# A change to a kernel

A Trainium2 kernel in raw Bass. Each change is traced through the code before it is run; then its result is given, and at the end why.

## The inputs

From the reference program:

~~~python
kernel_name = 'mk_gnn_preln_d2_gnn_r32_a1e572'
~~~

The reference program's inputs, by name, type and shape:

~~~text
x: float32 [3125, 128]
src: int32 [50000]
dst: int32 [50000]
edge_attr_16: float32 [50000, 16]
L0_gnn_W1: float32 [128, 128]
L0_gnn_b1: float32 [128]
L0_gnn_W2: float32 [128, 128]
L0_gnn_b2: float32 [128]
L1_gnn_weights: float32 [5, 128, 256]
L1_gnn_atts: float32 [5, 2, 256]
L1_gnn_biases: float32 [5, 128]
L1_gnn_edge_ws: float32 [5, 256, 16]
L1_gnn_edge_bs: float32 [5, 256]
~~~

## The kernel

This version passes the check below. Parts that the changes do not touch are left out, as marked.

~~~python
from contextlib import ExitStack
import concourse.bass as bass
from concourse import mybir
ALU = mybir.AluOpType
ACT = mybir.ActivationFunctionType
F32 = mybir.dt.float32
BF16 = mybir.dt.bfloat16
I32 = mybir.dt.int32
AX = mybir.AxisListType.X
P = 128
N = 3125
D = 128
E = 50000
H = 2
LAYERS = 5
FA = 16
NT = -(-N // P)
NP = NT * P
K = 28
TILES = 392
REAL = -(-E // P)
GRP = 4
WIN = 24
ROW = D + H
REG = 3
HF = H * FA
EC = HF + 2 * H
BIG = 1e30
LAST_BASE = NP - WIN
# ... lines 30 to 37 stand in the diff
TC = [sum(CH[:c]) for c in range(NC + 1)]
GROUPS = [(c, t, min(GRP, TC[c + 1] - t)) for c in range(NC) for t in range(TC[c], TC[c + 1], GRP)]
G = len(GROUPS)
GC = [[g for g in range(G) if GROUPS[g][0] == c] for c in range(NC)]
# ... lines 42 to 55 left out
    return max(0, len(GC[c]) - 3)
# ... lines 57 to 63 stand in the diff
        def sb(name, shape, dt=F32):
            return ctx.enter_context(nc.sbuf_tensor(name, shape, dt))
        def sem(name):
            return ctx.enter_context(nc.semaphore(name))
# ... lines 68 to 73 stand in the diff
        x_pj = x.rearrange("(j p) f -> p j f", p=P)
# ... lines 75 to 78 left out
        onehot = sb("onehot", [P, TILES, WIN])
        S = sb("S", [P, NT, H * D])
        est = sb("est", [P, 2, K, EC])
        at = sb("at", [P, NAT, K, FA])
        ai_win = sb("ai_win", [P, K, H, WIN])
        prod = sb("prod", [P, H * K * FA])
        pw = sb("pw", [P, 3, GRP, H, WIN])
        start_add = sb("start_add", [H * K, NC, P], BF16)
        end_add = sb("end_add", [H * K, NC, P], BF16)
        srci = sb("srci", [P, TILES], I32)
        bases = sb("bases", [1, TILES], I32)
        row_start = sb("row_start", [1, TILES], BF16)
        row_endR = sb("row_endR", [1, TILES], BF16)
        last_col = sb("last_col", [P, TILES], BF16)
# ... lines 93 to 101 left out
        sel = sb("sel", [1, H, P])
        identf = sb("identf", [P, P])
        ones = sb("ones", [P, P])
# ... lines 105 to 109 left out
        V4 = sb("V4", [P, LAYERS, 4])
# ... lines 111 to 113 left out
        noedge = sb("noedge", [P, NT])
        norm_dst = sb("norm_dst", [P, NT])
# ... lines 116 to 120 left out
        stat = sb("stat", [P, 6])
        mv = sb("mv", [P, 4])
        eps = sb("eps", [P, 1])
        xt = ring[:, 0:NT, :]
# ... lines 125 to 131 stand in the diff
        rowsf = ring[:, :, :].rearrange("p a b -> p (a b)")
        Sf = S[:, :, :].rearrange("p j f -> p (j f)")
        cut = [0]
        def part(base, n, dt=F32):
            words = n if dt != BF16 else (n + 1) // 2
            v = base[:, cut[0]:cut[0] + words]
            cut[0] += words
            return v if dt == F32 else v.bitcast(dt)[:, 0:n]
        key_i = part(accf, TILES, I32)
        lo_i = part(accf, TILES, I32)
# ... lines 142 to 160 stand in the diff
        h0 = part(accf, D)
# ... lines 162 to 197 stand in the diff
        def grp_sum(g, k):
            return bank[g % 3][:, k * REG * WIN:(k + 1) * REG * WIN]
        loaded = sem("loaded")
        loaded_rows = sem("loaded_rows")
# ... lines 202 to 218 stand in the diff
        acc_clean = sem("acc_clean")
# ... lines 220 to 271 left out
        s_ps = sem("s_ps")
# ... lines 273 to 281 stand in the diff
                     (WTs.rearrange("p l h f -> p (l h f)"), weightsT),
                     (attTs.rearrange("p l q -> p (l q)"), attT),
                     (ewo.rearrange("p l h k -> p (l h k)"), edge_woT)]
        N_LOADS = 16 * len(PRE_LOADS)
# ... lines 286 to 300 stand in the diff
                sp.dma_start(ebl[:, :], edge_b[layer:layer + 1, :].broadcast_to((P, H * D))).then_inc(lay_w, 16)
                sp.dma_start(biasl[:, :], biases[layer:layer + 1, :].broadcast_to((P, D))).then_inc(lay_w, 16)
                for q in range(4):
                    sp.dma_start(vrow[:, q, :], v_dram[4 * layer + q:4 * layer + q + 1, :].broadcast_to((P, D)))\
                        .then_inc(lay_w, 16)
            def edge_weights(layer):
                sp.dma_start(El[:, :], edge_w[layer * P:(layer + 1) * P, :]).then_inc(lay_e, 16)
                sp.dma_start(Bl, edge_bias[layer * EC:(layer + 1) * EC, :]).then_inc(lay_e, 16)
# ... lines 309 to 326 left out
            for layer in range(LAYERS):
# ... lines 328 to 334 left out
                for c in range(NC):
# ... lines 336 to 339 left out
                    if c == 2:
# ... lines 341 to 343 left out
                        if layer < LAYERS - 1:
                            sp.wait_ge(s_sb, NT * (layer + 1))
                            sp.wait_ge(dotted, DOTS * (layer + 1))
                            node_weights(layer + 1)
            sp.wait_ge(sums, LAYERS * G)
            sp.wait_ge(xmid_w, 16)
            sp.dma_start(xmid, x_mid_pj).then_inc(xmid_in, 16)
            for j in range(NT):
                n = P if j < NT - 1 else N - (NT - 1) * P
                sp.wait_ge(row_done, j + 1)
                sp.dma_start(out[j * P:j * P + n, :], xt[0:n, j, 0:D]).then_inc(out_w, 16)
# ... lines 355 to 366 stand in the diff
                    pool.wait_ge(gcn_sums, (t - RING) // GRP + 1)
# ... lines 368 to 376 left out
            for layer in range(LAYERS):
# ... lines 378 to 390 left out
                for j in range(NT + 3):
                    if j < NT:
                        pool.wait_ge(u_sb, NT * layer + j + 1)
                        nc.gpsimd.tensor_tensor(S[:, j, 0:D], S[:, j, 0:D], S[:, j, D:2 * D], ALU.add)\
                            .then_inc(self_sb, 1)
                    if j >= 3 and layer < LAYERS - 1:
# ... lines 397 to 419 stand in the diff
            act.wait_ge(xmid_w, 16)
            for j in range(NT):
                nc.scalar.activation(xt[:, j, 0:D], xt[:, j, 0:D], ACT.Relu, scale=sc[:, 2, 0, j:j + 1],
                                     bias=sc[:, 3, 0, j:j + 1]).then_inc(h_sb, 1)
            def windows(layer, c):
# ... lines 425 to 427 left out
                for g in GC[c]:
                    _, t, n = GROUPS[g]
                    _, base = nc.values_load_multi_w_load_instructions(
# ... lines 431 to 446 left out
            for layer in range(LAYERS):
# ... lines 448 to 471 left out
                for j in range(NT):
                    if layer < LAYERS - 1:
                        act.wait_ge(y_sb, NT * (layer + 1) + j + 1)
                        nc.scalar.activation(xt[:, j, 0:D], y[:, j % 2, :], ACT.Relu).then_inc(h_sb, 1)
                    if j + 3 < NT:
# ... lines 477 to 549 stand in the diff
                    pe.wait_ge(gcn_in[c % NGATH], 16 * K * (c // NGATH + 1))
# ... lines 551 to 554 left out
                for k in range(GRP):
                    t = g * GRP + k
                    ins = nc.tensor.matmul(grp_sum(g, k)[:, 0:WIN], ring[:, slot(t), 0:D], onehot[:, t, :],
# ... lines 558 to 618 left out
            for layer in range(LAYERS):
# ... lines 620 to 669 left out
                for j in range(NT):
# ... lines 671 to 677 left out
                    for h in range(H):
                        ins = nc.tensor.matmul(yb[:, h * D:(h + 1) * D], acc[:, h, jb],
                                               Wl[:, layer % 2, h * D:(h + 1) * D], start=False, stop=h == H - 1,
                                               skip_group_check=True)
                    ins.then_inc(y_ps, 1)
        @block.vector
        def _(v):
            steps = [0]
            def mark(ins):
                steps[0] += 1
                ins.then_inc(step, 1)
                return steps[0]
            def link(ins):
                v.wait_ge(step, mark(ins))
            def unlink():
                v.sem_clear(step)
# ... lines 694 to 850 stand in the diff
            v.wait_ge(acc_clean, 1)
            v.wait_ge(vT_ps, 1)
            V.tensor_copy(hT[0:LAYERS * 4, 0, :], bank[3][0:LAYERS * 4, 0:P]).then_inc(vT_sb, 1)
            def window_bases(t, n):
                _, base = nc.values_load_multi_w_load_instructions(
# ... lines 856 to 858 left out
            for g in range(GCN_G):
                base = window_bases(g * GRP, GRP)
# ... lines 861 to 1004 left out
            for layer in range(LAYERS):
# ... lines 1006 to 1080 left out
                for j in range(NT):
# ... lines 1082 to 1091 left out
                    v.wait_ge(step, half)
                    ins = V.scalar_tensor_tensor(out=yj, in0=yb[:, D:2 * D], scalar=c1[:, 1, j:j + 1],
                                                 in1=yj, op0=ALU.mult, op1=ALU.add).then_inc(y_sb, 1)
                    if not final and j >= 1:
                        dot(layer + 1, j - 1, 1, 1, xt[:, j - 1, D + 1:D + 2])
                    if final:
                        v.wait_ge(y_sb, n + j + 1)
                        V.tensor_tensor(xt[:, j, 0:D], yj, xmid[:, j, :], ALU.add).then_inc(row_done, 1)
                if not final:
# ... lines 1101 to 1107 stand in the diff
           L1_gnn_biases, L1_gnn_edge_ws, L1_gnn_edge_bs):
# ... lines 1109 to 1111 left out
    x, src, dst, ea = (np.asarray(a) for a in (x, src, dst, edge_attr_16))
    w, att, eb = (np.asarray(a) for a in (L1_gnn_weights, L1_gnn_atts, L1_gnn_edge_bs))
    ew, bi = np.asarray(L1_gnn_edge_ws), np.asarray(L1_gnn_biases)
    slots = TILES * P
    def padded(a, n, fill):
        return np.concatenate([a, np.full((n - a.shape[0],) + a.shape[1:], fill, a.dtype)])
    def columns(a):
        a = a.reshape((TILES, P) + a.shape[1:])
        return np.ascontiguousarray(np.swapaxes(a, 0, 1)).reshape(P, -1)
# ... lines 1121 to 1125 left out
    for h in range(H):
        cols = slice(h * D, (h + 1) * D)
        edge_rows[:, h * FA:(h + 1) * FA, cols] = ew.transpose(0, 2, 1)[:, :, cols]
        edge_rows[:, HF + h, cols] = eb[:, cols]
        bias_rows[:, HF + h, cols] = bi
# ... lines 1131 to 1137 stand in the diff
        W1=np.asarray(L0_gnn_W1), b1=np.asarray(L0_gnn_b1), W2=np.asarray(L0_gnn_W2), b2=np.asarray(L0_gnn_b2),
        weights=w.reshape(LAYERS * D, H * D),
        weightsT=w.reshape(LAYERS, D, H, D).transpose(3, 0, 2, 1).reshape(D, -1),
# ... lines 1141 to 1156 left out
~~~

## The check

Each version is built for the chip and then run in the instruction-level simulator with its race detector on. The run must end, and the outputs must be finite and agree with the reference within bounds. A version can fail by a data race, a semaphore race, a deadlock, NaN or inf, wrong values, a read of memory that it has not written, or a refusal by the build. The simulator fills memory that was never written with NaN and refuses most reads of bytes that still belong to an earlier tile. The race detector takes semaphore waits and drains, with what follows from them, as order. Queue order serves between TensorE's matmuls and transposes, except in the row-tile case below; on another engine it does not order a compute instruction's write after an earlier compute instruction's read, whatever the distance. It also counts as data races, when nothing orders them, two engines on one PSUM bank and 32-partition quadrant, reads included; two matmuls from different row tiles of one tiling mode into one bank and quadrant; and two Pool instructions in which different Q7 cores both read or both write the same 16 partitions, the cores being counted from each operand's start partition. A wait on an engine's compute instruction covers its earlier compute instructions. Most reads of SBUF or PSUM bytes last written under another tensor's name are refused, padding included.

## Change 1, to the kernel above

~~~diff
--- before.py
+++ after.py
@@ -30,8 +30,8 @@
 SLOPE = 0.2
 LN_EPS = 1e-5
 SM_EPS = 1e-16
-PG = 7
-NPG = TILES // PG
+PC = 28
+NPC = TILES // PC
 PAD_DST = 8191
 CH = [K] * 13 + [16, 11]
 NC = len(CH)
@@ -57,7 +57,7 @@
 def in_class(c, layer):
     per = sum(CH[k] for k in range(c % NGATH, NC, NGATH))
     return layer * per + sum(CH[k] for k in range(c % NGATH, c + 1, NGATH))
-def program(nc, x, src_rows, src_key, dst_col, dst_next_col, dst_flat, dst_first, dst_before,
+def program(nc, x, src_rows, src_key, src_flat, dst_col, dst_next_col, dst_flat, dst_first, dst_before,
             attr, W1, b1, W2, b2,
             weights, weightsT, attT, edge_w, edge_b, edge_woT, biases, edge_bias, out):
     with ExitStack() as ctx:
@@ -68,6 +68,7 @@
         table = nc.dram_tensor("table", (NP, ROW), F32, kind="Internal").ap()
         x_mid = nc.dram_tensor("x_mid", (NP, D), F32, kind="Internal").ap()
         ai_dram = nc.dram_tensor("ai_dram", (H * NT, P), F32, kind="Internal").ap()
+        lo_dram = nc.dram_tensor("lo_dram", (P, TILES), BF16, kind="Internal").ap()
         v_dram = nc.dram_tensor("v_dram", (LAYERS * 4, D), F32, kind="Internal").ap()
         table_pj = table.rearrange("(j p) f -> p j f", p=P)
         x_mid_pj = x_mid.rearrange("(j p) f -> p j f", p=P)
@@ -125,7 +126,6 @@
         xmid = ring[:, NT:2 * NT, 0:D]
         Bl = y[0:EC, :, :].rearrange("p b f -> p (b f)")
         aiT = fwd[0:H * NT, :]
-        identb = prod[:, 0:P // 2].bitcast(BF16)
         dump = prod[:, :].rearrange("p (b f) -> p b f", f=D)
         accf = acc[:, :, :].rearrange("p r n -> p (r n)")
         aif = ai_rows[:, :, :].rearrange("p r n -> p (r n)")
@@ -142,19 +142,24 @@
         hi_i = part(accf, TILES, I32)
         dstc_i = part(accf, TILES, I32)
         dstn_i = part(accf, TILES, I32)
+        flat_i = part(accf, TILES, I32)
         dst_f = part(accf, TILES)
         dstn_f = part(accf, TILES)
-        deg_e = part(accf, TILES)
         n_e = part(accf, TILES)
         r_e = part(accf, TILES)
+        rowb = part(accf, TILES)
         row0_i = part(accf, TILES + 1, I32)
         row1_i = part(accf, TILES + 1, I32)
         row0_f = part(accf, TILES + 1)
         row1_f = part(accf, TILES + 1)
         WTs = part(accf, LAYERS * H * P).rearrange("p (l h f) -> p l h f", l=LAYERS, h=H)
+        lof = part(accf, TILES, BF16)
+        hi_d = part(accf, TILES, BF16)
         norm_src = part(accf, NT)
+        n_rest = part(accf, NT)
         s_deg = part(accf, 4 * NT)
         s_nd = part(accf, NT)
+        e_rest = part(accf, PC)
         w1s = part(accf, D)
         b1s = part(accf, D)
         gs = part(accf, D)
@@ -162,36 +167,36 @@
         h0T = part(accf, 1)
         h0b = part(accf, P)
         xrow = part(accf, D)
-        attb = part(accf, P)
+        iota_f = part(accf, WIN)
+        iota_b = part(accf, P, BF16)
         ewo = part(accf, LAYERS * H * (FA + 1)).rearrange("p (l h k) -> p l h k", l=LAYERS, h=H)
         attTs = part(accf, LAYERS * 4).rearrange("p (l q) -> p l q", l=LAYERS)
         assert cut[0] <= REG * NP
         cut[0] = 0
-        oh_lo = part(rowsf, 2 * PG * P, BF16).rearrange("p (b t l) -> p b t l", b=2, t=PG)
-        oh_loT = part(rowsf, 2 * PG * P, BF16).rearrange("p (b t l) -> p b t l", b=2, t=PG)
-        wparts = part(rowsf, 2 * PG * 4 * NT, BF16).rearrange("p (b t q h) -> p b t q h", b=2, t=PG, q=4)
-        picked = part(rowsf, PG * NT).rearrange("p (t h) -> p t h", t=PG)
-        parts4 = part(rowsf, TILES * 4, BF16).rearrange("p (t q) -> p t q", q=4)
-        lo_s = part(rowsf, TILES + PG, BF16)
-        hi_s = part(rowsf, TILES, BF16)
-        lo_d = part(rowsf, TILES, BF16)
-        hi_d = part(rowsf, TILES, BF16)
-        degp = part(rowsf, 2 * NT, BF16).rearrange("p (q h) -> p q h", q=2)
-        deg_i = part(rowsf, 3 * NT, I32).rearrange("p (q h) -> p q h", q=3)
-        iota_i = part(rowsf, P, I32)
-        iota_b = part(rowsf, P, BF16)
-        zeros_b = part(rowsf, P, BF16)
+        oh_lo = part(rowsf, 2 * P * PC, BF16).rearrange("p (b l t) -> p b l t", b=2, l=P)
+        oh_hi = part(rowsf, 2 * NT * PC, BF16).rearrange("p (b h t) -> p b h t", b=2, h=NT)
+        wparts = part(rowsf, 2 * 4 * NT * PC, BF16).rearrange("p (b q h t) -> p b q h t", b=2, q=4, h=NT)
+        parts = part(rowsf, 2 * 4 * PC, BF16).rearrange("p (b q t) -> p b q t", b=2, q=4)
+        hi_mask = part(rowsf, NT * PC, BF16).rearrange("p (h t) -> p h t", h=NT)
+        n_parts = part(rowsf, 3 * NT, BF16).rearrange("p (q h) -> p q h", q=3)
         assert cut[0] <= RING * ROW
         cut[0] = 0
-        rcur = part(aif, NC * P, I32).rearrange("p (c e) -> p c e", e=P)
-        rprev = part(aif, NC * P, I32).rearrange("p (c e) -> p c e", e=P)
-        rnext = part(aif, NC * P, I32).rearrange("p (c e) -> p c e", e=P)
+        lob = part(aif, 3 * PC * P, BF16).rearrange("p (b e) -> p b e", b=3)
+        picked = part(aif, PC * NT).rearrange("p (t h) -> p t h", t=PC)
+        iota_i = part(aif, P, I32)
+        iotap_i = part(aif, 1, I32)
+        iota_p = part(aif, 1)
         assert cut[0] <= H * NP
         cut[0] = 0
-        oh_hi_s = part(aif, TILES * NT, BF16).rearrange("p (t h) -> p t h", h=NT)
-        cut[0] = 0
-        oh_hi_d = part(Sf, TILES * NT, BF16).rearrange("p (t h) -> p t h", h=NT)
+        rcur = part(Sf, NC * P, I32).rearrange("p (c e) -> p c e", e=P)
+        rprev = part(Sf, NC * P, I32).rearrange("p (c e) -> p c e", e=P)
+        rnext = part(Sf, NC * P, I32).rearrange("p (c e) -> p c e", e=P)
+        lo_s = part(Sf, TILES, BF16)
+        hi_s = part(Sf, TILES, BF16)
+        lo_d = part(Sf, TILES, BF16)
         assert cut[0] <= NT * H * D
+        estf = est[:, :, :, :].rearrange("p b k e -> p (b k e)")
+        iota_rep = estf[:, 0:P * PC // 2].bitcast(BF16).rearrange("p (l t) -> p l t", l=P)
         w2s = ai_win[:, :, :, :].rearrange("p k h w -> p (k h w)")[:, 0:D]
         b2s = ai_win[:, :, :, :].rearrange("p k h w -> p (k h w)")[:, D:2 * D]
         bank = [ctx.enter_context(nc.psum_tensor(f"bank{i}", [P, 512], F32)) for i in range(8)]
@@ -202,17 +207,41 @@
         made = sem("made")
         step = sem("step")
         added = sem("added")
-        passed = {e: sem(f"passed_{e}") for e in ("dve", "act", "pe", "pool", "sp")}
-        att_spread = sem("att_spread")
+        key_in = sem("key_in")
+        flat_in = sem("flat_in")
+        row_in = sem("row_in")
+        dst_in = sem("dst_in")
+        pool_step = sem("pool_step")
+        lo_sb = sem("lo_sb")
+        lo_w = sem("lo_w")
+        lob_in = [sem(f"lob_in{i}") for i in range(3)]
         oh_ready = sem("oh_ready")
-        oh_used = sem("oh_used")
-        ohT_ps = sem("ohT_ps")
-        ohT_sb = sem("ohT_sb")
+        hist_used = sem("hist_used")
+        row0_sb = sem("row0_sb")
+        rowb_ps = sem("rowb_ps")
+        rowb_sb = sem("rowb_sb")
+        att_ps = sem("att_ps")
+        cnt_max = sem("cnt_max")
+        cnt_sqrt = sem("cnt_sqrt")
+        n_ready = sem("n_ready")
+        ohT_ready = sem("ohT_ready")
         look_ps = sem("look_ps")
         look_used = sem("look_used")
-        dve_pre = sem("dve_pre")
-        pe_pre = sem("pe_pre")
-        act_pre = sem("act_pre")
+        w_ready = sem("w_ready")
+        w_used = sem("w_used")
+        deg_max = sem("deg_max")
+        deg_sqrt = sem("deg_sqrt")
+        var_sb = sem("var_sb")
+        var_sqrt = sem("var_sqrt")
+        h0_sb = sem("h0_sb")
+        h0T_ps = sem("h0T_ps")
+        h0b_sb = sem("h0b_sb")
+        gs_ps = sem("gs_ps")
+        V4_sb = sem("V4_sb")
+        pre_y = sem("pre_y")
+        rows_sb = sem("rows_sb")
+        onehot_done = sem("onehot_done")
+        flags_done = sem("flags_done")
         gcn_in = [sem(f"gcn_in{i}") for i in range(NGATH)]
         gcn_sums = sem("gcn_sums")
         gcn_added = sem("gcn_added")
@@ -273,9 +302,7 @@
         s_sb = sem("s_sb")
         out_w = sem("out_w")
         block = ctx.enter_context(nc.Block())
-        PRE_LOADS = [(srci[:, :], src_rows), (key_i, src_key), (dstc_i, dst_col), (dstn_i, dst_next_col),
-                     (row0_i[0:1, :], dst_first),
-                     (row1_i[0:1, :], dst_before),
+        PRE_LOADS = [(srci[:, :], src_rows),
                      (w1s, W1), (b1s, b1.rearrange("(o d) -> o d", o=1).broadcast_to((P, D))),
                      (w2s, W2), (b2s, b2.rearrange("(o d) -> o d", o=1).broadcast_to((P, D))),
                      (xrow[0:1, :], x[0:1, :]),
@@ -286,15 +313,33 @@
         ROW_BLOCKS = [(0, 13, K), (13, 14, CH[13]), (14, 15, CH[14])]
         @block.sync
         def _(sp):
+            sp.dma_start(key_i, src_key).then_inc(key_in, 16)
+            sp.dma_start(flat_i, src_flat).then_inc(flat_in, 16)
+            sp.dma_start(row0_i[0:1, :], dst_first).then_inc(row_in, 16)
+            sp.dma_start(row1_i[0:1, :], dst_before).then_inc(row_in, 16)
+            sp.dma_start(dstc_i, dst_col).then_inc(dst_in, 16)
+            sp.dma_start(dstn_i, dst_next_col).then_inc(dst_in, 16)
             for dst, s in PRE_LOADS:
                 sp.dma_start(dst, s).then_inc(loaded, 16)
+            lo_flat = lo_dram.rearrange("(o p) t -> o (p t)", o=1)
+            def lo_chunk(n):
+                c = n % NPC
+                sp.dma_start(lob[:, n % 3, :], lo_flat[:, c * PC * P:(c + 1) * PC * P].broadcast_to((P, PC * P)))\
+                    .then_inc(lob_in[n % 3], 16)
+            sp.wait_ge(lo_sb, 1)
+            sp.dma_start(lo_dram, lof).then_inc(lo_w, 16)
             for hh in range(H):
                 for dst, off in ((rcur, 1), (rprev, 0), (rnext, 2)):
                     for ca, cb, k in ROW_BLOCKS:
                         v = dst_flat[0, off + TC[ca] * P:off + TC[cb] * P].rearrange("(c r e) -> r c e", r=k, e=P)
                         sp.dma_start(dst[hh * k:(hh + 1) * k, ca:cb, :], v).then_inc(loaded_rows, 16)
+            sp.wait_ge(lo_w, 16)
+            for c in range(NPC):
+                if c >= 3:
+                    sp.wait_ge(look_ps, c - 2)
+                lo_chunk(c)
             for j in range(NT):
-                sp.wait_ge(act_pre, 5 + j)
+                sp.wait_ge(rows_sb, j + 1)
                 sp.dma_start(table_pj[:, j, :], xt[:, j, :]).then_inc(table_w, 16)
             def node_weights(layer):
                 sp.dma_start(Wl[:, layer % 2, :], weights[layer * P:(layer + 1) * P, :]).then_inc(lay_w, 16)
@@ -355,12 +400,45 @@
             sp.wait_ge(out_w, 16 * NT)
         @block.gpsimd
         def _(pool):
-            nc.gpsimd.memset(ones[:, :], 1.0).then_inc(made, 1)
-            nc.gpsimd.memset(identf[:, :], 0.0).then_inc(made, 1)
-            nc.gpsimd.iota(iota_i, [[1, P]], base=0, channel_multiplier=0).then_inc(made, 1)
-            pool.wait_ge(made, 3)
-            nc.gpsimd.affine_select(out=identf[:, :], in_=identf[:, :], compare_op=ALU.not_equal, fill=1.0,
-                                    base=0, pattern=[[-1, P]], channel_multiplier=1).then_inc(made, 1)
+            psteps = [0]
+            def plink(ins):
+                psteps[0] += 1
+                ins.then_inc(pool_step, 1)
+                pool.wait_ge(pool_step, psteps[0])
+            GP = nc.gpsimd
+            GP.iota(iota_i, [[1, P]], base=0, channel_multiplier=0).then_inc(made, 1)
+            GP.iota(iotap_i, [[0, 1]], base=0, channel_multiplier=1).then_inc(made, 1)
+            GP.memset(ones[:, :], 1.0).then_inc(made, 1)
+            GP.memset(identf[:, :], 0.0).then_inc(made, 1)
+            pool.wait_ge(made, 4)
+            GP.affine_select(out=identf[:, :], in_=identf[:, :], compare_op=ALU.not_equal, fill=1.0,
+                             base=0, pattern=[[-1, P]], channel_multiplier=1).then_inc(made, 1)
+            plink(GP.tensor_copy(iota_f, iota_i[:, 0:WIN]))
+            pool.wait_ge(dst_in, 32)
+            plink(GP.tensor_copy(dst_f, dstc_i))
+            plink(GP.tensor_copy(dstn_f, dstn_i))
+            plink(GP.tensor_tensor(dstn_f, dst_f, dstn_f, ALU.subtract))
+            plink(GP.tensor_scalar(dstn_f, dstn_f, 0.0, None, ALU.is_equal))
+            plink(GP.tensor_scalar(last_col[:, :], dstn_f, -1.0, 1.0, ALU.mult, ALU.add))
+            pool.wait_ge(rowb_sb, 1)
+            plink(GP.tensor_tensor(r_e, dst_f, rowb, ALU.subtract))
+            plink(GP.tensor_tensor(onehot[:, :, :], r_e.unsqueeze(2).broadcast_to((P, TILES, WIN)),
+                                   iota_f.unsqueeze(1).broadcast_to((P, TILES, WIN)), ALU.subtract))
+            GP.tensor_scalar(onehot[:, :, :], onehot[:, :, :], 0.0, None, ALU.is_equal).then_inc(onehot_done, 1)
+            plink(GP.memset(sel[:, :, :], 0.0))
+            for h in range(H):
+                GP.memset(sel[:, h, h * FA:(h + 1) * FA], 1.0)
+                plink(GP.memset(sel[:, h, HF + h:HF + h + 1], 1.0))
+            pool.wait_ge(loaded_rows, 16 * 6 * len(ROW_BLOCKS))
+            for other, flags in ((rprev, start_add), (rnext, end_add)):
+                for ca, cb, k in ROW_BLOCKS:
+                    r, cs = slice(0, H * k), slice(ca, cb)
+                    fl = flags[r, cs, :]
+                    plink(GP.tensor_tensor(other[r, cs, :], rcur[r, cs, :], other[r, cs, :], ALU.subtract))
+                    plink(GP.tensor_scalar(fl if flags is start_add else flags[r, cs, ::-1], other[r, cs, :], 0.0, None,
+                                           ALU.is_equal))
+                    plink(GP.tensor_scalar(fl, fl, BIG, -BIG, ALU.mult, ALU.add))
+            pool.sem_inc(flags_done, 1)
             pool.wait_ge(table_w, 16 * NT)
             for t in range(TILES):
                 if t >= RING and t % GRP == 0:
@@ -397,23 +475,18 @@
                         clear_tile(NT * (layer + 1), j - 3)
         @block.scalar
         def _(act):
-            with act.Fori(0, NPG // 2) as i:
-                for b in range(2):
-                    g = 2 * i + b
-                    act.wait_ge(ohT_ps, g + 1)
-                    act.wait_ge(look_used, g + 1)
-                    nc.scalar.copy(oh_loT[:, b, :, :].rearrange("p t l -> p (t l)"),
-                                   bank[4 + b][:, 0:PG * P // 2].bitcast(BF16)).then_inc(ohT_sb, 1)
-            act.wait_ge(dve_pre, 4)
-            nc.scalar.activation(n_e, n_e, ACT.Sqrt).then_inc(act_pre, 1)
-            act.wait_ge(dve_pre, 6)
-            nc.scalar.activation(s_deg[:, 3 * NT:4 * NT], s_deg[:, 3 * NT:4 * NT], ACT.Sqrt).then_inc(act_pre, 1)
-            nc.scalar.activation(norm_src, norm_src, ACT.Sqrt).then_inc(act_pre, 1)
-            nc.scalar.activation(mv[0:1, 2:3], mv[0:1, 1:2], ACT.Sqrt, bias=eps[0:1, :]).then_inc(act_pre, 1)
+            act.wait_ge(rowb_ps, 1)
+            nc.scalar.copy(rowb, bank[7][:, 0:TILES]).then_inc(rowb_sb, 1)
+            act.wait_ge(cnt_max, 1)
+            nc.scalar.activation(norm_src, norm_src, ACT.Sqrt).then_inc(cnt_sqrt, 1)
+            act.wait_ge(var_sb, 1)
+            nc.scalar.activation(mv[0:1, 2:3], mv[0:1, 1:2], ACT.Sqrt, bias=eps[0:1, :]).then_inc(var_sqrt, 1)
+            act.wait_ge(deg_max, 1)
+            nc.scalar.activation(s_deg[:, 3 * NT:4 * NT], s_deg[:, 3 * NT:4 * NT], ACT.Sqrt).then_inc(deg_sqrt, 1)
             for j in range(NT):
-                act.wait_ge(dve_pre, 11 + j)
+                act.wait_ge(pre_y, j + 1)
                 nc.scalar.activation(xt[:, j, 0:D], y[:, j % 2, :], ACT.Relu,
-                                     scale=norm_src[:, j:j + 1]).then_inc(act_pre, 1)
+                                     scale=norm_src[:, j:j + 1]).then_inc(rows_sb, 1)
             act.wait_ge(ln_stat, 1)
             nc.scalar.activation(sc[:, 1, 0, :], sc[:, 0, 1, :], ACT.Sqrt, bias=eps[:, :]).then_inc(ln_std, 1)
             act.wait_ge(ln_coef, 1)
@@ -477,73 +550,67 @@
                         self_scale(layer, j + 3)
         @block.tensor
         def _(pe):
-            pe.wait_ge(made, 4)
+            def hist_chunk(c):
+                pe.wait_ge(oh_ready, 2 * (c + 1))
+                for k in range(PC):
+                    ins = nc.tensor.matmul(bank[k % 4][:, 0:NT], oh_lo[:, c % 2, :, k], oh_hi[:, c % 2, :, k],
+                                           start=c == 0 and k < 4, stop=c == NPC - 1 and k >= PC - 4,
+                                           skip_group_check=True)
+                ins.then_inc(hist_used, 1)
+            def look_chunk(c):
+                pe.wait_ge(ohT_ready, c + 1)
+                if c >= 2:
+                    pe.wait_ge(look_used, c - 1)
+                for k in range(PC):
+                    b, o = 4 + 2 * (c % 2) + k // (PC // 2), k % (PC // 2) * NT
+                    for q in range(3):
+                        ins = nc.tensor.matmul(bank[b][:, o:o + NT], lob[:, c % 3, k * P:(k + 1) * P],
+                                               n_parts[:, q, :], start=q == 0, stop=q == 2)
+                ins.then_inc(look_ps, 1)
+            def node_chunk(c):
+                pe.wait_ge(w_ready, c + 1)
+                for k in range(PC):
+                    ins = nc.tensor.matmul(bank[k % 4][:, 0:4 * NT].rearrange("p (q h) -> p q h", q=4),
+                                           oh_lo[:, c % 2, :, k], wparts[:, c % 2, :, :, k],
+                                           start=c == 0 and k < 4, stop=c == NPC - 1 and k >= PC - 4,
+                                           skip_group_check=True)
+                ins.then_inc(w_used, 1)
+            pe.wait_ge(made, 5)
+            hist_chunk(0)
+            hist_chunk(1)
+            pe.wait_ge(row0_sb, 1)
+            nc.tensor.matmul(bank[7][:, 0:TILES], ones[0:1, :], row0_f[0:1, 0:TILES], start=True, stop=True)\
+                .then_inc(rowb_ps, 1)
+            for c in range(2, NPC):
+                hist_chunk(c)
             pe.wait_ge(loaded, N_LOADS)
-            pe.wait_ge(dve_pre, 1)
             for l in range(LAYERS):
                 for h in range(H):
-                    nc.tensor.matmul(bank[0][:, (l * H + h) * 2:(l * H + h) * 2 + 2], WTs[:, l, h, :],
-                                     attTs[:, l, 2 * h:2 * h + 2], start=True, stop=True)
-            nc.tensor.matmul(bank[1][:, 0:TILES], ones[0:1, :], row0_f[0:1, 0:TILES], start=True, stop=True)\
-                .then_inc(pe_pre, 1)
-            for l in range(LAYERS):
-                for h in range(H):
-                    n = l * H + h
-                    pe.wait_ge(att_spread, n + 1)
-                    nc.tensor.matmul(bank[2][:, n * (FA + 1):(n + 1) * (FA + 1)], attb, ewo[:, l, h, :],
-                                     start=True, stop=True).then_inc(pe_pre, 1)
-            pe.wait_ge(dve_pre, 2)
-            nc.tensor.matmul(bank[3][:, 0:NT], zeros_b, zeros_b[:, 0:NT],
-                             start=True, stop=False, skip_group_check=True)
-            with pe.Fori(0, NPG // 2) as i:
-                for b in range(2):
-                    g = 2 * i + b
-                    pe.wait_ge(oh_ready, g + 1)
-                    pe.sem_inc(passed["pe"], 1)
-                    for k in range(PG):
-                        ins = nc.tensor.matmul(bank[3][:, 0:NT], oh_lo[:, b, k, :],
-                                               oh_hi_s[:, bass.ds(g * PG + k, 1), :].rearrange("p a h -> p (a h)"),
-                                               start=False, stop=False, skip_group_check=True)
-                    ins.then_inc(oh_used, 1)
-            pe.wait_ge(dve_pre, 3)
-            def look(i, b):
-                g = 2 * i + b
-                pe.wait_ge(oh_ready, NPG + g + 1)
-                pe.wait_ge(look_used, g + 1)
-                pe.sem_inc(passed["pe"], 1)
-                for k in range(PG):
-                    ins = nc.tensor.transpose(bank[4 + b][:, k * P // 2:(k + 1) * P // 2].bitcast(BF16),
-                                              oh_lo[:, b, k, :], identb[:, :])
-                ins.then_inc(ohT_ps, 1)
-                pe.wait_ge(ohT_sb, g + 1)
-                pe.sem_inc(passed["pe"], 1)
-                for k in range(PG):
-                    for q in range(2):
-                        ins = nc.tensor.matmul(bank[6 + b][:, k * NT:(k + 1) * NT], oh_loT[:, b, k, :],
-                                               degp[:, q, :], start=q == 0, stop=q == 1)
-                ins.then_inc(look_ps, 1)
-            with pe.Fori(0, NPG // 2) as i:
-                for b in range(2):
-                    look(i, b)
-            pe.wait_ge(dve_pre, 5)
-            nc.tensor.matmul(bank[0][:, 0:4 * NT], zeros_b, zeros_b[:, 0:4 * NT], start=True, stop=False, skip_group_check=True)
-            with pe.Fori(0, NPG // 2) as i:
-                for b in range(2):
-                    g = 2 * i + b
-                    pe.wait_ge(oh_ready, 2 * NPG + 1 + g + 1)
-                    pe.sem_inc(passed["pe"], 1)
-                    for k in range(PG):
-                        ins = nc.tensor.matmul(bank[0][:, 0:4 * NT], oh_lo[:, b, k, :],
-                                               wparts[:, b, k, :, :].rearrange("p q h -> p (q h)"),
-                                               start=False, stop=False, skip_group_check=True)
-                    ins.then_inc(oh_used, 1)
-            pe.wait_ge(dve_pre, 8)
-            nc.tensor.matmul(bank[4][:, 0:1], h0[0:1, :], ones[0:1, 0:1], start=True, stop=True).then_inc(pe_pre, 1)
-            pe.wait_ge(dve_pre, 9)
-            nc.tensor.matmul(bank[5][:, 0:D], h0b, w1s, start=True, stop=True).then_inc(pe_pre, 1)
-            pe.sem_clear(passed["pe"])
+                    o = (l * H + h) * 2
+                    nc.tensor.matmul(bank[4][:, o:o + 2], WTs[:, l, h, :], attTs[:, l, 2 * h:2 * h + 2],
+                                     start=True, stop=True)
+                    n = 128 + (l * H + h) * (FA + 1)
+                    ins = nc.tensor.matmul(bank[4][:, n:n + FA + 1],
+                                           attTs[:, l, 2 * h + 1:2 * h + 2].broadcast_to((P, P)),
+                                           ewo[:, l, h, :], start=True, stop=True)
+            ins.then_inc(att_ps, 1)
+            pe.wait_ge(h0_sb, 1)
+            nc.tensor.matmul(bank[5][:, 0:1], h0[0:1, :], ones[0:1, 0:1], start=True, stop=True).then_inc(h0T_ps, 1)
+            pe.wait_ge(h0b_sb, 1)
+            nc.tensor.matmul(bank[5][:, 128:128 + D], h0b, w1s, start=True, stop=True).then_inc(gs_ps, 1)
+            pe.wait_ge(n_ready, 1)
+            pe.wait_ge(V4_sb, 1)
+            look_chunk(0)
+            pe.wait_ge(rowb_sb, 1)
+            look_chunk(1)
+            for c in range(NPC):
+                node_chunk(c)
+                if c + 2 < NPC:
+                    look_chunk(c + 2)
+            pe.wait_ge(deg_max, 1)
             nc.tensor.transpose(bank[3][0:LAYERS * 4, 0:P], V4[:, :, :].rearrange("p l q -> p (l q)"),
                                 identf[:, :]).then_inc(vT_ps, 1)
+            pe.wait_ge(onehot_done, 1)
             for g in range(GCN_G):
                 if g % (K // GRP) == 0:
                     c = g // (K // GRP)
@@ -694,157 +761,140 @@
                 steps[0] = 0
             V = nc.vector
             V.memset(eps[:, :], LN_EPS)
-            link(V.memset(zeros_b, 0.0))
-            v.wait_ge(loaded, N_LOADS)
-            v.wait_ge(made, 4)
-            link(V.tensor_copy(row0_f[0:1, :], row0_i[0:1, :]))
-            link(V.tensor_copy(row1_f[0:1, :], row1_i[0:1, :]))
-            link(V.tensor_copy(identb[:, :], identf[:, :]))
-            v.sem_inc(dve_pre, 1)
-            for n in range(LAYERS * H):
-                l, h = divmod(n, H)
-                if n:
-                    v.wait_ge(pe_pre, n + 1)
-                link(V.tensor_scalar(attb, ones[:, :], attTs[:, l, 2 * h + 1:2 * h + 2], None, ALU.mult))
-                v.sem_inc(att_spread, 1)
-            link(V.tensor_scalar(bases[0:1, :], row0_f[0:1, 0:TILES], float(LAST_BASE), None, ALU.min))
-            link(V.tensor_tensor(r_e[0:1, :], row1_f[0:1, 0:TILES], row1_f[0:1, 1:TILES + 1], ALU.not_equal))
-            link(V.tensor_scalar(row_start[0:1, :], r_e[0:1, :], -BIG, None, ALU.mult))
-            link(V.tensor_tensor(r_e[0:1, :], row0_f[0:1, 0:TILES], row0_f[0:1, 1:TILES + 1], ALU.not_equal))
-            link(V.tensor_scalar(row_endR[0:1, ::-1], r_e[0:1, :], -BIG, None, ALU.mult))
-            link(V.memset(sel[:, :, :], 0.0))
-            for h in range(H):
-                V.memset(sel[:, h, h * FA:(h + 1) * FA], 1.0)
-                link(V.memset(sel[:, h, HF + h:HF + h + 1], 1.0))
-            v.wait_ge(loaded_rows, 16 * 6 * len(ROW_BLOCKS))
-            for other, flags in ((rprev, start_add), (rnext, end_add)):
-                for ca, cb, k in ROW_BLOCKS:
-                    r, cs = slice(0, H * k), slice(ca, cb)
-                    link(V.tensor_tensor(flags[r, cs, :] if flags is start_add else flags[r, cs, ::-1],
-                                         rcur[r, cs, :], other[r, cs, :], ALU.not_equal))
-                    link(V.tensor_scalar(flags[r, cs, :], flags[r, cs, :], -BIG, None, ALU.mult))
-            v.wait_ge(pe_pre, 1 + LAYERS * H)
-            link(V.tensor_copy(dst_f, dstc_i))
-            link(V.tensor_copy(dstn_f, dstn_i))
-            link(V.tensor_tensor(last_col[:, :], dst_f, dstn_f, ALU.not_equal))
-            link(V.tensor_tensor(r_e, dst_f, bank[1][:, 0:TILES], ALU.subtract))
-            link(V.tensor_copy(dstn_f[:, 0:P], iota_i))
-            link(V.tensor_copy(iota_b, dstn_f[:, 0:P]))
-            link(V.tensor_tensor(onehot[:, :, :], r_e.unsqueeze(2).broadcast_to((P, TILES, WIN)),
-                                 dstn_f[:, 0:WIN].unsqueeze(1).broadcast_to((P, TILES, WIN)), ALU.is_equal))
-            link(V.tensor_copy(V4[:, :, :].rearrange("p l q -> p (l q)"), bank[0][:, 0:LAYERS * 4]))
+            v.wait_ge(made, 2)
+            link(V.tensor_copy(iota_b, iota_i))
+            link(V.tensor_copy(iota_rep, iota_b.unsqueeze(2).broadcast_to((P, P, PC))))
+            link(V.tensor_copy(iota_p, iotap_i))
+            def split_key(key, lo, hi):
+                V.tensor_scalar(lo_i, key, P - 1, None, ALU.bitwise_and)
+                link(V.tensor_scalar(hi_i, key, 7, None, ALU.arith_shift_right))
+                V.tensor_copy(lo, lo_i)
+                link(V.tensor_copy(hi, hi_i))
+            def one_hots(c, n, lo, hi):
+                cs = slice(c * PC, (c + 1) * PC)
+                V.tensor_tensor(oh_lo[:, n % 2, :, :], lo[:, cs].unsqueeze(1).broadcast_to((P, P, PC)),
+                                iota_rep, ALU.is_equal).then_inc(oh_ready, 1)
+                V.tensor_tensor(oh_hi[:, n % 2, :, :], hi[:, cs].unsqueeze(1).broadcast_to((P, NT, PC)),
+                                iota_rep[:, 0:NT, :], ALU.is_equal).then_inc(oh_ready, 1)
+            v.wait_ge(key_in, 16)
+            split_key(key_i, lo_s, hi_s)
+            for c in range(NPC):
+                if c >= 2:
+                    v.wait_ge(hist_used, c - 1)
+                one_hots(c, c, lo_s, hi_s)
+                if c == 0:
+                    v.wait_ge(flat_in, 16)
+                    link(V.tensor_scalar(flat_i, flat_i, P - 1, None, ALU.bitwise_and))
+                    V.tensor_copy(lof, flat_i).then_inc(lo_sb, 1)
+                    v.wait_ge(row_in, 32)
+                    V.tensor_copy(row0_f[0:1, :], row0_i[0:1, :]).then_inc(row0_sb, 1)
+                    link(V.tensor_copy(row1_f[0:1, :], row1_i[0:1, :]))
+                if c == 2:
+                    v.wait_ge(dst_in, 32)
+                    split_key(dstc_i, lo_d, hi_d)
+                if c == 3:
+                    v.wait_ge(loaded, N_LOADS)
+                    link(V.bn_stats(stat[0:1, :], xrow[0:1, :]))
+                    link(V.bn_aggr(mv[0:1, 0:2], stat[0:1, :]))
+                    v.sem_inc(var_sb, 1)
+                if c == 4:
+                    v.wait_ge(row0_sb, 1)
+                    link(V.tensor_scalar(bases[0:1, :], row0_f[0:1, 0:TILES], float(LAST_BASE), None, ALU.min))
+                    for dst, a in ((row_start[0:1, :], row1_f), (row_endR[0:1, ::-1], row0_f)):
+                        link(V.tensor_tensor(n_e[0:1, :], a[0:1, 0:TILES], a[0:1, 1:TILES + 1], ALU.not_equal))
+                        link(V.tensor_scalar(dst, n_e[0:1, :], -BIG, None, ALU.mult))
+                if c == 5:
+                    v.wait_ge(var_sqrt, 1)
+                    link(V.reciprocal(mv[0:1, 3:4], mv[0:1, 2:3]))
+                    link(V.tensor_scalar(h0[0:1, :], xrow[0:1, :], mv[0:1, 0:1], mv[0:1, 3:4], ALU.subtract, ALU.mult))
+                    link(V.tensor_scalar(h0[0:1, :], h0[0:1, :], 0.0, None, ALU.max))
+                    v.sem_inc(h0_sb, 1)
+            def transposed_one_hot(n):
+                v.wait_ge(lob_in[n % 3], 16 * (n // 3 + 1))
+                V.tensor_scalar(lob[:, n % 3, :], lob[:, n % 3, :], iota_p, None, ALU.is_equal).then_inc(ohT_ready, 1)
+            v.wait_ge(hist_used, NPC)
+            link(V.tensor_copy(norm_src, bank[0][:, 0:NT]))
+            for i in range(1, 4):
+                link(V.tensor_tensor(norm_src, norm_src, bank[i][:, 0:NT], ALU.add))
+            link(V.tensor_scalar(norm_src, norm_src, 1.0, None, ALU.max))
+            v.sem_inc(cnt_max, 1)
+            transposed_one_hot(0)
+            one_hots(0, NPC, lo_d, hi_d)
+            v.wait_ge(cnt_sqrt, 1)
+            link(V.reciprocal(norm_src, norm_src))
+            link(V.tensor_copy(n_parts[:, 0, :], norm_src))
+            link(V.tensor_tensor(n_rest, norm_src, n_parts[:, 0, :], ALU.subtract))
+            link(V.tensor_copy(n_parts[:, 1, :], n_rest))
+            link(V.tensor_tensor(n_rest, n_rest, n_parts[:, 1, :], ALU.subtract))
+            link(V.tensor_copy(n_parts[:, 2, :], n_rest))
+            v.sem_inc(n_ready, 1)
+            V.memset(parts[:, 0, 3, :], 1.0)
+            V.memset(parts[:, 1, 3, :], 1.0)
+            transposed_one_hot(1)
+            v.wait_ge(att_ps, 1)
+            link(V.tensor_copy(V4[:, :, :].rearrange("p l q -> p (l q)"), bank[4][:, 0:LAYERS * 4]))
             link(V.tensor_copy(v17[:, :, :, :].rearrange("p l h k -> p (l h k)"),
-                               bank[2][:, 0:LAYERS * H * (FA + 1)]))
-            for key, lo, hi, oh in ((key_i, lo_s, hi_s, oh_hi_s), (dstc_i, lo_d, hi_d, oh_hi_d)):
-                link(V.tensor_scalar(lo_i, key, P - 1, None, ALU.bitwise_and))
-                link(V.tensor_scalar(hi_i, key, 7, None, ALU.arith_shift_right))
-                link(V.tensor_copy(lo[:, 0:TILES], lo_i))
-                link(V.tensor_copy(hi, hi_i))
-                link(V.tensor_tensor(oh, hi.unsqueeze(2).broadcast_to((P, TILES, NT)),
-                                     iota_b[:, 0:NT].unsqueeze(1).broadcast_to((P, TILES, NT)), ALU.is_equal))
-            link(V.memset(lo_s[:, TILES:TILES + PG], 0.0))
-            v.sem_inc(dve_pre, 1)
-            v.sem_inc(look_used, 2)
-            unlink()
-            def lo_onehot(b, g, lo):
-                link(V.tensor_tensor(oh_lo[:, b, :, :],
-                                     lo[:, bass.ds(g * PG, PG)].unsqueeze(2).broadcast_to((P, PG, P)),
-                                     iota_b.unsqueeze(1).broadcast_to((P, PG, P)), ALU.is_equal))
-            PE_A = 1 + LAYERS * H
-            v.sem_inc(oh_used, 2)
-            with v.Fori(0, NPG // 2) as i:
-                for b in range(2):
-                    g = 2 * i + b
-                    unlink()
-                    v.wait_ge(oh_used, g + 1)
-                    v.sem_inc(passed["dve"], 1)
-                    lo_onehot(b, g, lo_s)
-                    v.sem_inc(oh_ready, 1)
-            v.wait_ge(oh_used, NPG + 2)
-            unlink()
-            link(V.tensor_copy(norm_src, bank[3][:, 0:NT]))
-            link(V.tensor_copy(deg_i[:, 0, :], norm_src))
-            link(V.tensor_scalar(deg_i[:, 1, :], deg_i[:, 0, :], 255, None, ALU.bitwise_and))
-            link(V.tensor_tensor(deg_i[:, 2, :], deg_i[:, 0, :], deg_i[:, 1, :], ALU.subtract))
-            link(V.tensor_copy(degp[:, 0, :], deg_i[:, 1, :]))
-            link(V.tensor_copy(degp[:, 1, :], deg_i[:, 2, :]))
-            link(V.tensor_scalar(norm_src, norm_src, 1.0, None, ALU.max))
-            v.sem_inc(dve_pre, 1)
-            unlink()
-            lo_onehot(0, 0, lo_s)
-            v.sem_inc(oh_ready, 1)
-            with v.Fori(0, NPG // 2) as i:
-                for b in range(2):
-                    g = 2 * i + b
-                    unlink()
-                    lo_onehot(1 - b, g + 1, lo_s)
-                    v.sem_inc(oh_ready, 1)
-                    v.wait_ge(look_ps, g + 1)
-                    v.sem_inc(passed["dve"], 1)
-                    link(V.tensor_tensor(picked, bank[6 + b][:, 0:PG * NT].rearrange("p (t h) -> p t h", t=PG),
-                                         oh_hi_s[:, bass.ds(g * PG, PG), :], ALU.mult))
-                    link(V.tensor_reduce(deg_e[:, bass.ds(g * PG, PG)], picked, AX, ALU.add))
-                    v.sem_inc(look_used, 1)
-            unlink()
-            link(V.tensor_scalar(n_e, deg_e, 1.0, None, ALU.max))
-            v.sem_inc(dve_pre, 1)
-            v.wait_ge(act_pre, 1)
-            link(V.reciprocal(n_e, n_e))
-            link(V.tensor_copy(parts4[:, :, 0], n_e))
-            link(V.tensor_tensor(n_e, n_e, parts4[:, :, 0], ALU.subtract))
-            link(V.tensor_copy(parts4[:, :, 1], n_e))
-            link(V.tensor_tensor(n_e, n_e, parts4[:, :, 1], ALU.subtract))
-            link(V.tensor_copy(parts4[:, :, 2], n_e))
-            link(V.memset(parts4[:, :, 3], 1.0))
-            v.sem_inc(dve_pre, 1)
-            unlink()
-            with v.Fori(0, NPG // 2) as i:
-                for b in range(2):
-                    g = 2 * i + b
-                    unlink()
-                    v.wait_ge(oh_used, NPG + g + 1)
-                    v.sem_inc(passed["dve"], 1)
-                    lo_onehot(b, g, lo_d)
-                    link(V.tensor_tensor(
-                        wparts[:, b, :, :, :],
-                        oh_hi_d[:, bass.ds(g * PG, PG), :].unsqueeze(2).broadcast_to((P, PG, 4, NT)),
-                        parts4[:, bass.ds(g * PG, PG), :].unsqueeze(3).broadcast_to((P, PG, 4, NT)), ALU.mult))
-                    v.sem_inc(oh_ready, 1)
-            v.wait_ge(oh_used, 2 * NPG + 2)
-            unlink()
+                               bank[4][:, 128:128 + LAYERS * H * (FA + 1)]))
+            v.wait_ge(h0T_ps, 1)
+            link(V.tensor_copy(h0T, bank[5][:, 0:1]))
+            v.wait_ge(made, 5)
+            link(V.tensor_scalar(h0b, ones[:, :], h0T, None, ALU.mult))
+            v.sem_inc(h0b_sb, 1)
+            v.wait_ge(gs_ps, 1)
+            link(V.tensor_copy(gs, bank[5][:, 128:128 + D]))
+            v.sem_inc(V4_sb, 1)
+            def pick(n, out):
+                half, c = PC // 2, n % NPC
+                link(V.tensor_tensor(hi_mask, hi_s[:, c * PC:(c + 1) * PC].unsqueeze(1).broadcast_to((P, NT, PC)),
+                                     iota_rep[:, 0:NT, :], ALU.is_equal))
+                v.wait_ge(look_ps, n + 1)
+                for i in range(2):
+                    ins = V.tensor_tensor(picked[:, i * half:(i + 1) * half, :],
+                                          bank[4 + 2 * (n % 2) + i][:, 0:half * NT].rearrange("p (t h) -> p t h", t=half),
+                                          hi_mask[:, :, i * half:(i + 1) * half].rearrange("p h t -> p t h"), ALU.mult)
+                link(ins)
+                link(V.tensor_reduce(out[:, c * PC:(c + 1) * PC], picked, AX, ALU.add))
+                v.sem_inc(look_used, 1)
+            for c in range(NPC):
+                pick(c, n_e)
+                b, ne = c % 2, n_e[:, c * PC:(c + 1) * PC]
+                if c >= 2:
+                    v.wait_ge(w_used, c - 1)
+                link(V.tensor_copy(parts[:, b, 0, :], ne))
+                link(V.tensor_tensor(e_rest, ne, parts[:, b, 0, :], ALU.subtract))
+                link(V.tensor_copy(parts[:, b, 1, :], e_rest))
+                link(V.tensor_tensor(e_rest, e_rest, parts[:, b, 1, :], ALU.subtract))
+                link(V.tensor_copy(parts[:, b, 2, :], e_rest))
+                v.wait_ge(oh_ready, 2 * (NPC + c + 1))
+                V.tensor_tensor(wparts[:, b, :, :, :], oh_hi[:, b, :, :].unsqueeze(1).broadcast_to((P, 4, NT, PC)),
+                                parts[:, b, :, :].unsqueeze(2).broadcast_to((P, 4, NT, PC)), ALU.mult).then_inc(w_ready, 1)
+                if c + 2 < NPC:
+                    transposed_one_hot(c + 2)
+                if c + 1 < NPC:
+                    if c >= 1:
+                        v.wait_ge(w_used, c)
+                    one_hots(c + 1, NPC + c + 1, lo_d, hi_d)
+            v.wait_ge(w_used, NPC)
             link(V.tensor_copy(s_deg, bank[0][:, 0:4 * NT]))
+            for i in range(1, 4):
+                link(V.tensor_tensor(s_deg, s_deg, bank[i][:, 0:4 * NT], ALU.add))
+            link(V.tensor_scalar(noedge[:, :], s_deg[:, 3 * NT:4 * NT], 0.0, -BIG, ALU.is_equal, ALU.mult))
+            link(V.tensor_scalar(s_deg[:, 3 * NT:4 * NT], s_deg[:, 3 * NT:4 * NT], 1.0, None, ALU.max))
+            v.sem_inc(deg_max, 1)
             link(V.tensor_tensor(s_deg[:, NT:2 * NT], s_deg[:, NT:2 * NT], s_deg[:, 2 * NT:3 * NT], ALU.add))
             link(V.tensor_tensor(s_nd, s_deg[:, 0:NT], s_deg[:, NT:2 * NT], ALU.add))
-            link(V.tensor_scalar(noedge[:, :], s_deg[:, 3 * NT:4 * NT], 0.0, -BIG, ALU.is_equal, ALU.mult))
-            link(V.tensor_copy(norm_dst[:, :], s_deg[:, 3 * NT:4 * NT]))
-            link(V.tensor_scalar(s_deg[:, 3 * NT:4 * NT], s_deg[:, 3 * NT:4 * NT], 1.0, None, ALU.max))
-            link(V.bn_stats(stat[0:1, :], xrow[0:1, :]))
-            link(V.bn_aggr(mv[0:1, 0:2], stat[0:1, :]))
-            v.sem_inc(dve_pre, 1)
-            v.wait_ge(act_pre, 4)
+            link(V.memset(xt[:, :, D:ROW], 0.0))
+            v.wait_ge(deg_sqrt, 1)
             link(V.reciprocal(norm_dst[:, :], s_deg[:, 3 * NT:4 * NT]))
-            link(V.reciprocal(norm_src, norm_src))
             link(V.tensor_tensor(s_nd, s_nd, norm_dst[:, :], ALU.mult))
-            v.sem_inc(dve_pre, 1)
-            link(V.reciprocal(mv[0:1, 3:4], mv[0:1, 2:3]))
-            link(V.tensor_scalar(h0[0:1, :], xrow[0:1, :], mv[0:1, 0:1], mv[0:1, 3:4], ALU.subtract, ALU.mult))
-            link(V.tensor_scalar(h0[0:1, :], h0[0:1, :], 0.0, None, ALU.max))
-            v.sem_inc(dve_pre, 1)
-            v.wait_ge(pe_pre, PE_A + 1)
-            link(V.tensor_copy(h0T, bank[4][:, 0:1]))
-            link(V.tensor_scalar(h0b, ones[:, :], h0T, None, ALU.mult))
-            v.sem_inc(dve_pre, 1)
-            v.wait_ge(pe_pre, PE_A + 2)
-            link(V.tensor_copy(gs, bank[5][:, 0:D]))
-            link(V.memset(xt[:, :, D:ROW], 0.0))
-            v.sem_inc(dve_pre, 1)
             for j in range(NT):
                 if j >= 2:
-                    v.wait_ge(act_pre, 5 + j - 2)
-                link(V.scalar_tensor_tensor(out=y[:, j % 2, :], in0=gs, scalar=s_nd[:, j:j + 1], in1=b1s,
-                                            op0=ALU.mult, op1=ALU.add))
-                v.sem_inc(dve_pre, 1)
-            v.wait_ge(act_pre, 4 + NT)
+                    v.wait_ge(rows_sb, j - 1)
+                V.scalar_tensor_tensor(out=y[:, j % 2, :], in0=gs, scalar=s_nd[:, j:j + 1], in1=b1s,
+                                       op0=ALU.mult, op1=ALU.add).then_inc(pre_y, 1)
+            v.wait_ge(rows_sb, NT)
+            v.wait_ge(onehot_done, 1)
+            v.wait_ge(flags_done, 1)
             for i in range(3):
                 V.memset(bank[i][:, :], 0.0)
             V.memset(accf, 0.0).then_inc(acc_clean, 1)
@@ -1101,7 +1151,7 @@
                     v.wait_ge(h_sb, n + NT)
                     dot(layer + 1, NT - 1, 0, 1, xt[:, NT - 1, D:D + 1])
                     dot(layer + 1, NT - 1, 1, 1, xt[:, NT - 1, D + 1:D + 2])
-_INS = ['x', 'src_rows', 'src_key', 'dst_col', 'dst_next_col', 'dst_flat', 'dst_first',
+_INS = ['x', 'src_rows', 'src_key', 'src_flat', 'dst_col', 'dst_next_col', 'dst_flat', 'dst_first',
         'dst_before', 'attr', 'W1', 'b1', 'W2', 'b2',
         'weights', 'weightsT', 'attT', 'edge_w', 'edge_b', 'edge_woT', 'biases', 'edge_bias']
 def kernel(x, src, dst, edge_attr_16, L0_gnn_W1, L0_gnn_b1, L0_gnn_W2, L0_gnn_b2, L1_gnn_weights, L1_gnn_atts,
@@ -1131,7 +1181,7 @@
     arrays = dict(
         x=padded(x, NP, 0),
         src_rows=src0,
-        src_key=columns(padded(src, slots, 4095)),
+        src_key=columns(padded(src, slots, 4095)), src_flat=padded(src, slots, 4095).reshape(P, TILES),
         dst_col=columns(d1[:slots]), dst_next_col=columns(d1[1:slots + 1]), dst_flat=flat,
         dst_first=flat[:, 1::P], dst_before=flat[:, 0:(TILES + 1) * P:P],
         attr=columns(padded(ea, slots, 0)),
~~~

### Trace

1. The hunks, in order.
 - Constants: PG=7 becomes PC=28, so NPC=14.
 - Signature: `src_flat` is added. DRAM: `lo_dram` is added, [128,392] BF16. `identb` on `prod` goes.
 - Carve-ups of `accf`, `rowsf`, `aif` and `Sf` change, and `iota_rep` is laid over `est`.
 - Semaphores: `passed`, `dve_pre`, `act_pre`, `pe_pre` and others go; about thirty named ones come.
 - SP: key, flat, row and dst loads come first, then the `lo_dram` write, row blocks, `lob` chunks and table rows.
 - Pool: takes over `last_col`, `onehot`, `sel` and the flags.
 - ACT: one copy of `rowb`, three Sqrts, 25 Relus.
 - PE: histogram in banks 0-3, `rowb` in 7, attention products in 4, h0 in 5, lookups in 4-7, node sums in 0-3.
 - DVE: the whole prelude is rewritten.
 - Host: `src_flat` is passed.

2. Do the new carve-ups fit? `accf` has 3*3200 = 9600 words. Eleven [392] parts make 4312, four of 393 bring 5884, WTs 7164, lof and hi_d 7556, the NT-sized parts 7731, e_rest 7759, w1s/b1s/gs 8143, h0, h0T, h0b and xrow 8528, iota_f and iota_b 8616, ewo 8786, attTs 8806. `aif` takes 5376+700+128+1+1 = 6206 of 6400. `Sf` takes 5760+3*196 = 6348 of 6400. `iota_rep` takes 1792 of est's 2016 words. `rowsf` takes 3584+700+2800+112+350+38 = 7584 words, needing RING of at least 59. The line that sets RING is left out, so that assert cannot be closed here; no tensor grows.

3. SP's `lob` path. `src_flat` is reshaped to (P, TILES), so `lo_flat` is plain edge order and chunk c, column k*128+e is edge (c*28+k)*128+e, matching `columns`. V writes `lof` and increments `lo_sb`; SP waits for it before the DMA, and `lo_w` 16 precedes the first `lo_chunk`. Chunk 3 overwrites slot 0 after `look_ps` 1, which follows PE's reads; chunk 13 waits for `look_ps` 11 and overwrites slot 1, last read by chunk 10. V waits `lob_in[n % 3]` at 16*(n//3+1), and two increments on one of these never overlap, because `look_ps` sits between them. The source is bf16 and so is the destination, so there is no cast on the HWDGE queue.

4. Pool's new work. `made` rises in Pool order: V waits 2 for the two iotas, Pool waits 4, PE waits 5. Each dependent pair runs through the wait for `made` 4 or through `plink`, a real semaphore wait, which the Trainium skill's GPSIMD page asks for where a later instruction reads what other cores wrote. All operands start at partition 0 and none is in PSUM; `rowb` is copied out by ACT first. The flag is equal*BIG-BIG: 0 when equal, -BIG otherwise, the same values as before. The reversed write followed by an in-place scale over `fl` touches the same elements. Pool needs `rowb_sb`, which is followed in step 6.

5. V's first trips. `iota_b`, `iota_rep` and `iota_p` are linked. After `key_in`, `split_key` fills lo_s and hi_s, its last link covering both copies. c=0: one_hots raises `oh_ready` to 2; `flat_in` and `row_in` are DMAs already issued, so `lo_sb` and `row0_sb` rise. c=1: `oh_ready` 4. c=2 waits `hist_used` 1, which PE gives after `oh_ready` 2. dst columns are split. c=3 waits `hist_used` 2 and `loaded`, then bn_stats, bn_aggr and `v.sem_inc(var_sb, 1)`.

6. PE meanwhile runs hist_chunk(0) and (1), waits `row0_sb` 1 (given in c=0), writes bank 7 and increments `rowb_ps`. It goes on with chunks 2 onward, each waiting for `oh_ready` 2*(c+1). ACT starts with `act.wait_ge(rowb_ps, 1)`, which is met, copies `rowb` and raises `rowb_sb`. Pool is released. Bank 7 is PE then ACT with a wait between, and the lookup into banks 6 and 7 for chunk 1 waits on `rowb_sb`. This part is ordered.

7. c=4: V waits `hist_used` 3 and `row0_sb`, both met, and writes bases, row_start and row_endR with links. c=5: V waits `hist_used` 4, met, emits one_hots (`oh_ready` 12), then meets `v.wait_ge(var_sqrt, 1)`. Who raises `var_sqrt`? Only ACT's `activation(mv[0:1, 2:3], ...).then_inc(var_sqrt, 1)`.

8. Where is ACT then? Its stream after the rowb copy is `act.wait_ge(cnt_max, 1)`, the Sqrt of norm_src, then `act.wait_ge(var_sb, 1)`, then the Sqrt that raises `var_sqrt`. So ACT must pass `cnt_max` 1 first. The Trainium skill's PSUM page states that the ScalarE queue is strict FIFO, and the wait stands ahead in its stream, so the later activation cannot go around it.

9. Who raises `cnt_max`? Only `v.sem_inc(cnt_max, 1)` on V, after `v.wait_ge(hist_used, NPC)` and the four-bank sum, all after the `for c in range(NPC)` loop. V is inside that loop at c=5, as the indentation of `if c == 5:` shows, with c=6..13 still to issue. V waits for ACT's `var_sqrt`; ACT waits for V's `cnt_max`. No third engine increments either semaphore in the printed lines. PE stops at hist_chunk(6), needing `oh_ready` 14 against 12, so `hist_used` stays at 6 of 14.

10. Could the order be broken by an initial value or another increment? `var_sqrt` and `cnt_max` are fresh names, each with a single increment, and no clear or preload is printed. The cycle is independent of timing: even if `var_sb` is 1 long before, ACT still stands at `cnt_max`.

11. Remaining places, briefly. The histogram starts each of banks 0-3 once (k<4 at c=0), so no `first_mm` clears live bits later. PE's node_chunk(0) restarts banks 0-3 after `w_ready`, which follows V's reads of the histogram. `look_used` c-1 guards the 4/5 and 6/7 pairs. The attention products share bank 4 but each is a single matmul at disjoint columns, so clearing bits loses nothing. `V4_sb` guards banks 4 and 5 before lookups. wparts is protected by `w_used` c-1, oh_lo by `w_used` c. `attTs ... broadcast_to` as a stationary operand is a zero step along the free dimension, fp32 with fp32 ewo; no printed rule is broken. In the part that does run before the stop, no unordered pair was found.

12. Weighing. The V/ACT cycle over `var_sqrt` and `cnt_max` is certain on every schedule and comes early in the prelude. The only earlier possibility is a build refusal through the unseen RING or an operand check, which nothing printed supports. The forecast is a deadlock with V at c=5, ACT at `cnt_max`, and PE, SP and Pool stuck behind them.

Verdict before the run: it deadlocks (chance of passing: 2 in 100).

### Result

The version deadlocked.

~~~text
DeadlockException: Deadlock detected!
simulate(): machine quiescent with 55 timeline(s) still parked — deadlock:
  core 0 I-24427: parked on SemWait { wait: SyncWait { sync_type: semaphore, id: 115, ant_name: Some("oh_ready"), wait_mode: sem_ge_imm, wait_value: Some(14), wait_reg: None }, receive_overhead_ns: 29 }
  core 0 I-2444
~~~

## Trying a fix

Steps 7 to 9 found this fault: the parked wait on `oh_ready` for 14 is PE's in `hist_chunk(6)`, starved by the `var_sqrt`/`cnt_max` cycle. The message is cut after it. ACT has to serve `var_sb` before it waits for `cnt_max`.

~~~diff
--- before.py
+++ after.py
@@ -478,8 +478,8 @@
             act.wait_ge(rowb_ps, 1)
             nc.scalar.copy(rowb, bank[7][:, 0:TILES]).then_inc(rowb_sb, 1)
+            act.wait_ge(var_sb, 1)
+            nc.scalar.activation(mv[0:1, 2:3], mv[0:1, 1:2], ACT.Sqrt, bias=eps[0:1, :]).then_inc(var_sqrt, 1)
             act.wait_ge(cnt_max, 1)
             nc.scalar.activation(norm_src, norm_src, ACT.Sqrt).then_inc(cnt_sqrt, 1)
-            act.wait_ge(var_sb, 1)
-            nc.scalar.activation(mv[0:1, 2:3], mv[0:1, 1:2], ACT.Sqrt, bias=eps[0:1, :]).then_inc(var_sqrt, 1)
             act.wait_ge(deg_max, 1)
             nc.scalar.activation(s_deg[:, 3 * NT:4 * NT], s_deg[:, 3 * NT:4 * NT], ACT.Sqrt).then_inc(deg_sqrt, 1)
~~~

`var_sb` rises at c=3 and needs nothing from ACT, so V passes c=5 and finishes the histogram; `cnt_max` and `deg_max` then rise in ACT's order. The patch adds no count and no space. The lookup and node loops, never reached before, recount without a cycle, and their buffers are guarded by `look_ps`, `look_used` and `w_used`. What remains is a race or value fault there, or in left-out lines that use the re-laid buffers. Chance of passing: 80 in 100.

The patched version passed the check.

The pass confirms that the cycle was the only fault the check could find: the lookup and node loops, which the stopped run never reached, ran clean (the patched version was not run on a chip). The patch cures the fault by order alone, with no wait added and nothing of the change given up. Moving the `if c == 5:` block below `v.sem_inc(cnt_max, 1)` would likely break the cycle too; no run tested it.

## Why change 1 failed

The deciding rule comes from the code: each of the two semaphores has one increment, and each increment stands behind the other's wait. Before the change ScalarE's Sqrts followed `dve_pre` in the order in which VectorE raised it, and VectorE waited for `act_pre` 4 only after `dve_pre` 6. A chip would hang as well (not run), since the Trainium skill's page on hangs lists unsatisfiable semaphore waits as a cause.

The trace in hindsight. The forecast was right, and steps 7 to 9 decided it. The space sums recount to 8806, 6206, 6348, 1792 and 7584.

Step 2 left the `RING` assert open because its line is left out. The result settles that doubt, since the program was built and simulated. Step 11's findings on the lookup and node phases lie beyond the stop, so the failing run did not test them. The patched version keeps those lines and passes, which bears them out in the simulator.

To carry over. When the shared semaphores of a prelude are split into named ones, list each engine's waits and increments in program order. Check that every wait, in a loop or not, is served by increments that can be reached without anything that the waiting engine issues after that wait.
